# Probability-times-values stage of the attention pipeline: accumulator addressing by phase and placement of its steps in the phase schedule

A Trainium2 kernel in raw Bass, reviewed for correctness before it was run.

## The reference

~~~python
import numpy as np
import jax
import jax.numpy as jnp
def _softmax(x, axis=-1):
    return jax.nn.softmax(x, axis=axis)
def _gelu(x):
    return jax.nn.gelu(x, approximate=True)
def _silu(x):
    return jax.nn.silu(x)
def _sigmoid(x):
    return jax.nn.sigmoid(x)
def _layernorm(x, axis=-1, eps=1e-05):
    m = jnp.mean(x, axis=axis, keepdims=True)
    v = jnp.var(x, axis=axis, keepdims=True)
    return (x - m) / jnp.sqrt(v + eps)
def _scatter_add(tgt, idx, src, axis=0):
    return tgt.at[idx].add(src)
def _segment_sum(src, seg, n):
    return jax.ops.segment_sum(src, seg, n)
kernel_name = 'mk_xattn_ffn_d1_seqx_r8_38d9ca'
def setup_inputs(seed: int=0):
    np.random.seed(seed)
    _w = jnp.asarray
    def _rec_inputs():
        import jax
        import jax.numpy as jnp
        _rk = jax.random.key(seed)
        x = -0.0003929 + 0.9999 * jax.random.normal(jax.random.fold_in(_rk, 1), (8, 256, 256), jnp.float32)
        _lenS = 256 - jax.random.randint(jax.random.fold_in(_rk, 7), (8,), 0, max(1, 256 // 4) + 1, jnp.int32)
        _lenS2 = 1601 - jax.random.randint(jax.random.fold_in(_rk, 8), (8,), 0, max(1, 1601 // 4) + 1, jnp.int32)
        _ctx_2048P = jax.random.normal(jax.random.fold_in(_rk, 11), (8, 16, 256), jnp.float32)
        _ctx_2048c = jax.random.dirichlet(jax.random.fold_in(_rk, 511), 0.3 * jnp.ones((16,), jnp.float32), (8, 1601))
        _ctx_2048t = jnp.einsum('bsk,bkd->bsd', _ctx_2048c, _ctx_2048P)
        _ctx_2048t = _ctx_2048t * jax.lax.rsqrt(jnp.mean(jnp.square(_ctx_2048t)) + 1e-12) * 0.953939
        ctx_2048 = -0.000514642 + 1.00011 * (_ctx_2048t + 0.3 * jax.random.normal(jax.random.fold_in(_rk, 611), (8, 1601, 256), jnp.float32))
        return (x, ctx_2048)
    x, ctx_2048 = _rec_inputs()
    def _L0_xattn_setup():
        import jax, jax.numpy as jnp
        import numpy as np
        FEAT = 256
        G = 16
        DG = FEAT // G
        key = jax.random.key(seed)
        ks = jax.random.split(key, 8)
        bs, N1, N2 = (2, 512, 64)
        s = 1.0 / np.sqrt(FEAT)
        return {'ref_feat': jax.random.normal(ks[0], (bs, N1, FEAT), jnp.float32), 'sup_feat': jax.random.normal(ks[1], (bs, N2, FEAT), jnp.float32), 'W_fc': jax.random.normal(ks[2], (FEAT, FEAT), jnp.float32) * s, 'b_fc': jnp.zeros((FEAT,), jnp.float32), 'W_q': jax.random.normal(ks[3], (FEAT, FEAT), jnp.float32) * s, 'b_q': jnp.zeros((FEAT,), jnp.float32), 'W_k': jax.random.normal(ks[4], (FEAT, FEAT), jnp.float32) * s, 'b_k': jnp.zeros((FEAT,), jnp.float32), 'W_v': jax.random.normal(ks[5], (FEAT, FEAT, 1, 1), jnp.float32) * 0.01, 'b_v': jnp.zeros((FEAT,), jnp.float32)}
    _L0_xattn_all = _L0_xattn_setup()
    _L0_xattn_in = {k: v for k, v in _L0_xattn_all.items() if k in ('W_fc', 'b_fc', 'W_q', 'b_q', 'W_k', 'b_k', 'W_v', 'b_v')}
    del _L0_xattn_all
    def _L0_ffn_setup():
        import jax, jax.numpy as jnp
        import numpy as np
        H, I, E, K = (256, 512, 8, 2)
        B, S = (1, 256)
        def _silu_mul(gu):
            d = gu.shape[-1] // 2
            return jax.nn.silu(gu[..., :d]) * gu[..., d:]
        key = jax.random.key(seed)
        ks = jax.random.split(key, 6)
        w_scale = 0.02
        return {'x': jax.random.normal(ks[0], (B, S, H), jnp.float32), 'gate_w': jax.random.normal(ks[1], (H, E), jnp.float32) * w_scale, 'base_gate_up': jax.random.normal(ks[2], (H, 2 * I), jnp.float32) * w_scale, 'base_down': jax.random.normal(ks[3], (I, H), jnp.float32) * w_scale, 'expert_gate_up': jax.random.normal(ks[4], (E, H, 2 * I), jnp.float32) * w_scale, 'expert_down': jax.random.normal(ks[5], (E, I, H), jnp.float32) * w_scale}
    _L0_ffn_all = _L0_ffn_setup()
    _L0_ffn_in = {k: v for k, v in _L0_ffn_all.items() if k in ('gate_w', 'base_gate_up', 'base_down', 'expert_gate_up', 'expert_down')}
    del _L0_ffn_all
    return {'x': x, 'ctx_2048': ctx_2048, 'L0_xattn_W_fc': _L0_xattn_in['W_fc'], 'L0_xattn_b_fc': _L0_xattn_in['b_fc'], 'L0_xattn_W_q': _L0_xattn_in['W_q'], 'L0_xattn_b_q': _L0_xattn_in['b_q'], 'L0_xattn_W_k': _L0_xattn_in['W_k'], 'L0_xattn_b_k': _L0_xattn_in['b_k'], 'L0_xattn_W_v': _L0_xattn_in['W_v'], 'L0_xattn_b_v': _L0_xattn_in['b_v'], 'L0_ffn_gate_w': _L0_ffn_in['gate_w'], 'L0_ffn_base_gate_up': _L0_ffn_in['base_gate_up'], 'L0_ffn_base_down': _L0_ffn_in['base_down'], 'L0_ffn_expert_gate_up': _L0_ffn_in['expert_gate_up'], 'L0_ffn_expert_down': _L0_ffn_in['expert_down']}
def reference(x, ctx_2048, L0_xattn_W_fc, L0_xattn_b_fc, L0_xattn_W_q, L0_xattn_b_q, L0_xattn_W_k, L0_xattn_b_k, L0_xattn_W_v, L0_xattn_b_v, L0_ffn_gate_w, L0_ffn_base_gate_up, L0_ffn_base_down, L0_ffn_expert_gate_up, L0_ffn_expert_down):
    import jax
    import jax.numpy as jnp
    def _L0_xattn_ref(ref_feat, sup_feat, W_fc, b_fc, W_q, b_q, W_k, b_k, W_v, b_v):
        import jax, jax.numpy as jnp
        import numpy as np
        FEAT = 256
        G = 16
        DG = FEAT // G
        bs, N1, _ = ref_feat.shape
        sup = jax.nn.relu(sup_feat @ W_fc.T + b_fc)
        ref = jax.nn.relu(ref_feat @ W_fc.T + b_fc)
        q = (ref @ W_q.T + b_q).reshape(bs, N1, G, DG)
        k = (sup @ W_k.T + b_k).reshape(bs, -1, G, DG)
        aff = jnp.einsum('bqhd,bkhd->bhqk', q, k) * (1.0 / np.sqrt(DG))
        p = jax.nn.softmax(aff, axis=-1)
        out_h = jnp.einsum('bhqk,bkf->bhqf', p, sup)
        Wv = W_v.reshape(G, DG, FEAT)
        attn = jnp.einsum('bhqf,hjf->bqhj', out_h, Wv).reshape(bs, N1, FEAT) + b_v
        return ref + attn
    def _L0_ffn_ref(x, gate_w, base_gate_up, base_down, expert_gate_up, expert_down):
        import jax, jax.numpy as jnp
        import numpy as np
        H, I, E, K = (256, 512, 8, 2)
        B, S = (1, 256)
        def _silu_mul(gu):
            d = gu.shape[-1] // 2
            return jax.nn.silu(gu[..., :d]) * gu[..., d:]
        base_y = _silu_mul(x @ base_gate_up) @ base_down
        b, s, h = x.shape
        xf = x.reshape(-1, h)
        n = xf.shape[0]
        n_exp = gate_w.shape[1]
        probs = jax.nn.softmax((xf @ gate_w).astype(jnp.float32), axis=-1)
        w, idx = jax.lax.top_k(probs, K)
        w = (w / w.sum(axis=-1, keepdims=True)).astype(x.dtype)
        comb = jnp.zeros((n, n_exp), x.dtype).at[jnp.arange(n)[:, None], idx].add(w)
        out = jnp.zeros_like(xf)
        for e in range(n_exp):
            y = _silu_mul(xf @ expert_gate_up[e]) @ expert_down[e]
            out = out + comb[:, e:e + 1] * y
        return out.reshape(b, s, h) + base_y
    x = x + _L0_xattn_ref(_layernorm(x, axis=-1), ctx_2048, L0_xattn_W_fc, L0_xattn_b_fc, L0_xattn_W_q, L0_xattn_b_q, L0_xattn_W_k, L0_xattn_b_k, L0_xattn_W_v, L0_xattn_b_v)
    x = x + _L0_ffn_ref(_layernorm(x, axis=-1), L0_ffn_gate_w, L0_ffn_base_gate_up, L0_ffn_base_down, L0_ffn_expert_gate_up, L0_ffn_expert_down)
    return x
_drawn_inputs = setup_inputs
def setup_inputs(seed=0):
    import zlib
    import numpy as np
    out = dict(_drawn_inputs(seed))
    spreads = {'L0_xattn_b_fc': (0.0, 0.1),
     'L0_xattn_b_q': (0.0, 0.8),
     'L0_xattn_b_k': (0.0, 0.8),
     'L0_xattn_b_v': (0.0, 0.1)}
    factors = {'L0_xattn_W_q': 8.0,
     'L0_xattn_W_k': 8.0,
     'L0_ffn_gate_w': 4.73,
     'L0_ffn_base_gate_up': 2.917,
     'L0_ffn_base_down': 2.918,
     'L0_ffn_expert_gate_up': 4.088,
     'L0_ffn_expert_down': 4.101}
    for name, (base, spread) in spreads.items():
        noise = np.random.default_rng([zlib.crc32(name.encode()), seed]).standard_normal(out[name].shape)
        drawn = base * np.exp(spread * noise) if base else spread * noise
        out[name] = jnp.asarray(drawn.astype(out[name].dtype))
    for name, factor in factors.items():
        out[name] = (out[name] * factor).astype(out[name].dtype)
    return out
~~~

## The kernel before

This version passed the check below.

Parts that the change does not touch are left out, as marked.

~~~python
from contextlib import ExitStack
import concourse.bass as bass
from concourse import mybir
F32 = mybir.dt.float32
F32R = mybir.dt.float32r
I32 = mybir.dt.int32
U32 = mybir.dt.uint32
ALU = mybir.AluOpType
ACT = mybir.ActivationFunctionType
AX = mybir.AxisListType
P = 128
B = 8
NQ = 256
NK = 1601
D = 256
KC = D // P
H = 16
DH = D // H
PAIRS = H // 2
EPS = 1e-5
QT = NQ // P
KT = -(-NK // P)
GROUPS = 4
GP = PAIRS // GROUPS
GQ = 2 * GP * QT
PHASES = B * GROUPS
VS = DH + 1
GV = 2 * GP * VS
VW = GV + 32 - VS
CHUNKS = [(0, 384, 0), (384, 384, 0), (768, 384, 0), (1151, 450, 1)]
CW = max(w for _, w, _ in CHUNKS)
CT = 4
VALUE_STORES = 2 * len(CHUNKS) + 1
RANGES = [(0, 402), (402, 400), (802, 400), (NK - 400, 400)]
SCORES = len(RANGES) * GQ
BANKS = 3
def key_rows(kt):
    return min(P, NK - kt * P)
def chunk_tiles(c):
    last = KT if c == len(CHUNKS) - 1 else 3 * c + 3
    return [(kt, kt * P - CHUNKS[c][0], key_rows(kt)) for kt in range(3 * c, last)]
STEP = [
    ["p 0", "0 xturn 0", "p 1"],
    ["S", "v 0", "S", "0 xturn 1"],
    ["S"],
    ["S", "S", "v 1", "S", "chi", "S"],
    ["S", "S", "prev 8", "prev 9", "prev 10", "prev 11", "prev 12", "accout", "S", "0 xchi"],
    ["S", "S", "f 0", "S", "S"],
    ["S", "f 1", "S", "S"],
    ["fhi", "S", "out", "V 0", "V 1", "S"],
    ["S", "S", "0 xfc"],
    ["S", "S"],
    ["1 xp", "S", "1 xres", "V 2", "V 3", "V 4", "V 5", "tm", "S"],
    ["S", "S"],
    ["S", "S", "V 6", "V 7", "S", "S", "S"],
]
ORDER = [x for step in STEP for x in step]
AHEAD = ORDER[ORDER.index("tm"):].count("S")
def phase_items():
    items, n = [], AHEAD
    for step in STEP:
        row = []
        for text in step:
            words = text.split()
            g = int(words.pop(0)) if words[0].isdigit() else None
            kind, arg = words[0], int(words[1]) if len(words) > 1 else 0
            if kind == "S":
                kind, arg = ("S1", n) if n < SCORES else ("S2", n - SCORES)
                n += 1
            row.append((g, kind, arg))
        items.append(row)
    assert n == SCORES + AHEAD, n
    return items
ITEMS = phase_items()
NO_BANK = ("chi", "fhi", "xchi", "V", "prev", "accout")
def active(b, g, kind):
    p = GROUPS * b + g
    if kind in ("f", "chi", "fhi"):
        return p + 6 < PHASES
    if kind in ("p", "v"):
        return p + 5 < PHASES
    if kind in ("S1", "tm"):
        return p + 1 < PHASES
    if kind == "S2":
        return p + 2 < PHASES
    if kind[0] == "x":
        return b + 1 < B
    if kind in ("out", "prev", "accout"):
        return p > 0
    return True
def items_of(b, g, s):
    return [(kind, arg) for at, kind, arg in ITEMS[s] if at in (None, g) and active(b, g, kind)]
PRE = [("xturn", 0, 0), ("xturn", 0, 1), ("xchi", 0, 0), ("chi", 0, 0), ("f", 0, 0), ("f", 0, 1), ("chi", 1, 0),
       ("fhi", 0, 0), ("xfc", 0, 0), ("f", 1, 0), ("f", 1, 1), ("chi", 2, 0), ("xp", 0, 0),
       ("p", 0, 0), ("p", 0, 1), ("v", 0, 0), ("v", 0, 1), ("fhi", 1, 0), ("xres", 0, 0),
       ("f", 2, 0), ("f", 2, 1), ("chi", 3, 0), ("p", 1, 0), ("p", 1, 1), ("v", 1, 0), ("v", 1, 1), ("fhi", 2, 0),
       ("f", 3, 0), ("f", 3, 1), ("chi", 4, 0), ("p", 2, 0), ("p", 2, 1), ("v", 2, 0), ("v", 2, 1), ("fhi", 3, 0)]
PRE += [("S", 0, n) for n in range(0, 8)]
PRE += [("f", 4, 0), ("f", 4, 1), ("chi", 5, 0), ("p", 3, 0), ("p", 3, 1), ("v", 3, 0), ("v", 3, 1), ("fhi", 4, 0)]
PRE += [("S", 0, n) for n in range(8, 16)]
PRE += [("f", 5, 0), ("f", 5, 1), ("p", 4, 0), ("p", 4, 1), ("v", 4, 0), ("v", 4, 1), ("fhi", 5, 0)]
PRE += [("S", 0, n) for n in range(16, 32)] + [("S", 1, n) for n in range(AHEAD)] + [("tm", 0, 0)]
FIRST_CHUNKS = 5
class Unit:
# ... lines 105 to 114 left out
PRE_AT = {u: n for n, u in enumerate([u for u in PRE if u[0] not in NO_BANK])}
PRE_UNITS = len(PRE_AT)
BODY_AT, AT_END = {}, PRE_UNITS
for _b in range(B):
    for _g in range(GROUPS):
        for _s in range(KT):
            for _kind, _arg in items_of(_b, _g, _s):
                if _kind not in NO_BANK:
                    BODY_AT[_b, _g, _kind, _arg] = AT_END
                    AT_END += 1
UNITS = BODY_AT[2, 0, "p", 0] - BODY_AT[1, 0, "p", 0]
assert UNITS % BANKS == 0, UNITS
LOOP_TO = 6
# ... lines 128 to 140 left out
def setup(nc, t, x, ctx_t, weights, w_q, b_v):
    with ExitStack() as tmp:
        wraw = tmp.enter_context(nc.sbuf_tensor("wraw", [P, 3, KC, D], F32))
        ones = tmp.enter_context(nc.sbuf_tensor("ones_row", [PAIRS, NK], F32))
        w_in = [tmp.enter_context(nc.semaphore(f"w_in{i}")) for i in range(3)]
        small_in = tmp.enter_context(nc.semaphore("small_in"))
        w_hi_done = tmp.enter_context(nc.semaphore("w_hi_done"))
        w_lo_done = tmp.enter_context(nc.semaphore("w_lo_done"))
        stats_done = tmp.enter_context(nc.semaphore("stats_done"))
        var_done = tmp.enter_context(nc.semaphore("var_done"))
        rstd_done = tmp.enter_context(nc.semaphore("rstd_done"))
        set_done = tmp.enter_context(nc.semaphore("set_done"))
        ones_done = tmp.enter_context(nc.semaphore("ones_done"))
        ones_in = tmp.enter_context(nc.semaphore("ones_in"))
        tokens = x.rearrange("b (t p) d -> p (b t) d", p=P)
        with nc.Block() as block:
# ... lines 157 to 176 left out
            def _(pool):
# ... lines 178 to 180 left out
                pool.affine_select(out=t.ident[:, :], in_=t.ident[:, :], compare_op=ALU.not_equal, fill=1.0,
                                   base=0, pattern=[[-1, P]], channel_multiplier=1).then_inc(set_done, 1)
                pool.memset(t.vst[:, :, :].rearrange("p k (h s) -> p k h s", s=VS)[:, :, :, DH:VS], 1.0)\
                    .then_inc(set_done, 1)
                pool.memset(t.v[:, :, :, GV:VW], 1.0).then_inc(set_done, 1)
# ... lines 186 to 213 left out
def attention(nc, t, x, ctx_t, x1):
    parts_at = nc.dram_tensor("parts_at", [B, 2, D, NK], F32).ap()
    q_at = nc.dram_tensor("q_at", [B, 2, D, NQ], F32).ap()
    v_at = nc.dram_tensor("v_at", [B, P, KT, H * VS], F32).ap()
    with ExitStack() as ctx:
        def sb(name, shape, dt):
            return ctx.enter_context(nc.sbuf_tensor(name, shape, dt))
        def sem(name):
            return ctx.enter_context(nc.semaphore(name))
# ... lines 223 to 232 left out
        xhi = sb("xhi", [P, KC, NQ], F32R)
        xlo = sb("xlo", [P, KC, NQ], F32R)
        xfc = sb("xfc", [P, KC, NQ], F32)
        xparts = sb("xparts", [P, 2, KC, NQ], F32R)
        resx = sb("resx", [P, QT, D], F32)
        res = sb("res", [P, QT, D], F32)
        prob = t.prob
        accsb = sb("accsb", [P, NQ], F32)
        att = accsb[:, 0:P].rearrange("p (q j d) -> p q j d", q=QT, d=DH)
        rec = sb("rec", [P, QT, 4], F32)
        mx = sb("mx", [P, GQ, len(RANGES)], F32)
        mxr = sb("mxr", [P, GQ], F32)
        mrow = sb("mrow", [GQ, P], F32R)
        st = [ctx.enter_context(nc.psum_tensor(f"st{i}", [P, 4 * NQ], F32)) for i in range(2)]
        acc = ctx.enter_context(nc.psum_tensor("acc", [P, 512], F32))
        side = [ctx.enter_context(nc.psum_tensor(f"side{i}", [P, 512], F32)) for i in range(BANKS)]
# ... lines 249 to 266 left out
        pv_done = sem("pv_done")
        acc_out = sem("acc_out")
        rec_done = sem("rec_done")
        x1_ready = sem("x1_ready")
# ... lines 271 to 280 left out
        def known(value):
            return not (isinstance(value, int) and value <= 0)
        def after(eng, s, value):
            if known(value):
                eng.wait_ge(s, value)
# ... lines 286 to 289 left out
        def bank_free(eng, u):
            after(eng, side_free[u.bank], u.free())
        def pe_turn_x(pe, u, b, k):
            pe.wait_ge(xn_done, QT * b + QT)
# ... lines 294 to 297 left out
        def pe_fc_x(pe, u, b):
            pe.wait_ge(xlo_done, b + 1)
            bank_free(pe, u)
            for m in range(KC):
                i = 0
                for k in range(KC):
                    for wt, mov in ((t.whi, xhi), (t.whi, xlo), (t.wlo, xhi)):
                        mm = pe.matmul(side[u.bank][:, m * NQ:(m + 1) * NQ], wt[:, 0, k, m * P:(m + 1) * P],
                                       mov[:, k, :], start=(i == 0), stop=(i == 3 * KC - 1))
                        i += 1
            mm.then_inc(side_full, 1)
        def pe_proj_x(pe, u, u_fc):
            unit_out(pe, u_fc)
            bank_free(pe, u)
            for m in range(KC):
                for k in range(KC):
                    mm = pe.matmul(side[u.bank][:, m * NQ:(m + 1) * NQ], t.wq[:, k, m * P:(m + 1) * P], xfc[:, k, :],
                                   start=(k == 0), stop=(k == KC - 1))
            mm.then_inc(side_full, 1)
# ... lines 317 to 336 left out
        def pe_proj(pe, u, q, c, m):
            pe.wait_ge(lo_f, q + 1)
            pe_half(pe, u, c, m, 1, fhi, flo)
        def pe_val(pe, u, q, c, i):
            pe.wait_ge(lo_f, q + 1)
            bank_free(pe, u)
            for j, (_, o, rows) in enumerate(chunk_tiles(c)[2 * i:2 * i + 2]):
                n = 0
                for k in range(KC):
                    for a, wt in ((fhi, t.whi), (fhi, t.wlo), (flo, t.whi)):
                        mm = pe.matmul(side[u.bank][0:rows, j * D:(j + 1) * D], a[:, k, o:o + rows], wt[:, 2, k, :],
                                       start=(n == 0), stop=(n == 3 * KC - 1))
                        n += 1
            mm.then_inc(side_full, 1)
        def pe_stack_in(pe, b, g):
            pe.wait_ge(kst_in[g], 48 * (b if g < 2 else b + 1))
            pe.wait_ge(qst_in[g], 96 * (b + 1))
        def pe_score(pe, u, g, n):
            bank_free(pe, u)
            r, hq = divmod(n, GQ)
            o, w = RANGES[r]
            pair, col = GP * g + hq // 4, hq % 4
            pe.matmul(side[u.bank][:, 0:w], t.qst[0:96, pair, col * P:(col + 1) * P], t.kst[0:96, pair, o:o + w],
                      start=True, stop=True).then_inc(side_full, 1)
        def pe_turn_max(pe, u, p):
            pe.wait_ge(mx_done, p + 1)
            bank_free(pe, u)
            pe.transpose(side[u.bank][0:GQ, 0:P], mxr[:, :], t.ident[:, :]).then_inc(side_full, 1)
        def pe_out(pe, u, p):
            pe.wait_ge(acc_out, p + 1)
            bank_free(pe, u)
            for q in range(QT):
                mm = pe.transpose(side[u.bank][:, q * P:(q + 1) * P], accsb[:, q * P:(q + 1) * P], t.ident[:, :])
            mm.then_inc(side_full, 1)
        def pe_transposed_scores(pe, p, g, s):
            if s == 0:
                pe.wait_ge(row_in, 16 * (p + 1))
            after(pe, exp_done, KT * p + s - 1)
            rows, into = key_rows(s), st[(KT * g + s) % 2]
            for i in range(GP):
                mm = pe.matmul(into[0:rows, i * 2 * NQ:(i + 1) * 2 * NQ],
                               t.kst[0:97, GP * g + i, s * P:s * P + rows],
                               t.qst[0:97, GP * g + i, :], start=True, stop=True)
            mm.then_inc(st_full, 1)
        def pe_values(pe, p, b, g, kt):
            rows = key_rows(kt)
            pe.wait_ge(exp_done, KT * p + kt + 1)
            if kt == 0:
                pe.wait_ge(v_in[g], 32 * (b + 1))
                after(pe, acc_out, p)
            for j in range(4):
                mm = pe.matmul(acc[32 * j:32 * j + 32, 0:NQ], t.v[0:rows, g, kt, VS * j:VS * j + 32],
                               prob[0:rows, kt, j * NQ:(j + 1) * NQ], start=(kt == 0), stop=(kt == KT - 1))
            mm.then_inc(pv_done, 1)
        def act_exp(act, p, g, s):
            rows = key_rows(s)
            act.wait_ge(st_full, KT * p + s + 1)
            after(act, pv_done, KT * (p - 1) + s + 1)
            act.activation(prob[0:rows, s, :], st[(KT * g + s) % 2][0:rows, :], ACT.Exp,
                           scale=float(DH) ** -0.5).then_inc(exp_done, 1)
        def act_turned_x(act, u, b, k):
            unit_full(act, u)
            after(act, xlo_done, b)
            act.activation(xr[:, k, :], side[u.bank][:, 0:NQ], ACT.Copy).then_inc(side_free[u.bank], 1)
        def act_high_x(act, u_turn):
            for u in u_turn:
                unit_out(act, u)
            act.activation(xhi[:, :, :], xr[:, :, :], ACT.Copy).then_inc(xhi_done, 1)
        def act_fc_x(act, u):
            unit_full(act, u)
            for m in range(KC):
                op = act.activation(xfc[:, m, :], side[u.bank][:, m * NQ:(m + 1) * NQ], ACT.Relu,
                                    bias=t.bias[:, 0, m:m + 1])
            op.then_inc(side_free[u.bank], 1)
        def act_proj_x(act, u, b):
            unit_full(act, u)
            after(act, q_out, 16 * b)
            for m in range(KC):
                op = act.activation(xparts[:, 0, m, :], side[u.bank][:, m * NQ:(m + 1) * NQ], ACT.Identity,
                                    bias=t.bias[:, 1, m:m + 1])
            op.then_inc(xphi_done, 1)
        def act_chunk_high(act, q, c):
            w = CHUNKS[c][1]
            act.wait_ge(raw_in, 16 * (q + 1))
            act.activation(chi[:, :, 0:w], raw[:, :, 0:w], ACT.Copy).then_inc(hi_c, 1)
        def act_fc(act, u, q, c, m):
            w = CHUNKS[c][1]
            unit_full(act, u)
            after(act, lo_f, q)
            act.activation(fc[:, m, 0:w], side[u.bank][:, 0:w], ACT.Relu, bias=t.bias[:, 0, m:m + 1])\
               .then_inc(side_free[u.bank], 1)
        def act_fc_high(act, u_fc, c):
            w = CHUNKS[c][1]
            for u in u_fc:
                unit_out(act, u)
            act.activation(fhi[:, :, 0:w], fc[:, :, 0:w], ACT.Copy).then_inc(hi_f, 1)
        def act_proj(act, u, q, c, m):
            w = CHUNKS[c][1]
            unit_full(act, u)
            after(act, parts_out, 32 * q)
            act.activation(parts[:, 0, m, 0:w], side[u.bank][:, 0:w], ACT.Identity, bias=t.bias[:, 2, m:m + 1])\
               .then_inc(phi_done, 1)
        def act_val(act, u, b, c, i):
            tiles = chunk_tiles(c)[2 * i:2 * i + 2]
            unit_full(act, u)
            after(act, v_out, 16 * (VALUE_STORES * b + 2 * c))
            same = len(tiles) == 2 and tiles[1][2] == P
            for j, k in [(0, 2)] if same else [(j, 1) for j in range(len(tiles))]:
                rows = tiles[j][2]
                dst = vst[0:rows, 2 * i + j:2 * i + j + k, :].rearrange("p k (h s) -> p k h s", s=VS)
                op = act.activation(dst[:, :, :, 0:DH], side[u.bank][0:rows, j * D:(j + k) * D]
                                    .rearrange("p (k h s) -> p k h s", k=k, s=DH), ACT.Copy)
            op.then_inc(side_free[u.bank], 1)
        def act_max_row(act, u, p):
            unit_full(act, u)
            after(act, row_in, 16 * p)
            act.activation(mrow[:, :], side[u.bank][0:GQ, 0:P], ACT.Copy, scale=-1.0)\
               .then_inc(side_free[u.bank], 1)
# ... lines 455 to 458 left out
                dve.tensor_scalar(xn[:, q, :], xin[:, q, :], mean, rstd, ALU.subtract, ALU.mult).then_inc(xn_done, 1)
        def dve_proj_x(dve, u, b):
            dve.wait_ge(xphi_done, b + 1)
            for m in range(KC):
                op = dve.scalar_tensor_tensor(xparts[:, 1, m, :], in0=side[u.bank][:, m * NQ:(m + 1) * NQ],
                                              scalar=t.bias[:, 1, m:m + 1], in1=xparts[:, 0, m, :].bitcast(F32),
                                              op0=ALU.add, op1=ALU.subtract)
            op.then_inc(side_free[u.bank], 1)
        def dve_resid_x(dve, u, b):
            unit_full(dve, u)
            after(dve, res_in, b)
            dve.tensor_tensor(resx[:, :, :], side[u.bank][:, :].rearrange("p (q d) -> p q d", q=QT), xin[:, :, :],
                              ALU.add).then_inc(side_free[u.bank], 1)
        def dve_proj(dve, u, q, c, m):
            w = CHUNKS[c][1]
            dve.wait_ge(phi_done, KC * q + m + 1)
            dve.scalar_tensor_tensor(parts[:, 1, m, 0:w], in0=side[u.bank][:, 0:w], scalar=t.bias[:, 2, m:m + 1],
                                     in1=parts[:, 0, m, 0:w].bitcast(F32), op0=ALU.add, op1=ALU.subtract)\
               .then_inc(side_free[u.bank], 1)
        def dve_score(dve, u, p, n):
            r, hq = divmod(n, GQ)
            if n == 0:
                after(dve, mx_done, p)
            unit_full(dve, u)
            dve.tensor_reduce(mx[:, hq, r:r + 1], side[u.bank][:, 0:RANGES[r][1]], AX.X, ALU.max)\
               .then_inc(side_free[u.bank], 1)
        def dve_max(dve, u_last):
            for u in u_last:
                unit_out(dve, u)
            dve.tensor_reduce(mxr[:, :], mx[:, :, :], AX.X, ALU.max).then_inc(mx_done, 1)
        def dve_acc_out(dve, p):
            dve.wait_ge(pv_done, KT * (p + 1))
            after(dve, x1_ready, p)
            dve.tensor_copy(accsb[:, :], acc[:, 0:NQ]).then_inc(acc_out, 1)
        def dve_out(dve, u, p, b, g):
            unit_full(dve, u)
            o = side[u.bank][:, 0:NQ].rearrange("p (q j s) -> p q j s", q=QT, s=32)
            dve.reciprocal(rec[:, :, :], o[:, :, :, DH]).then_inc(rec_done, 1)
            dve.wait_ge(rec_done, p + 1)
            dve.tensor_tensor(att, o[:, :, :, 0:DH], rec[:, :, :].unsqueeze(3).broadcast_to([P, QT, 4, DH]),
                              ALU.mult).then_inc(side_free[u.bank], 1)
            unit_out(dve, u)
            if g == 0:
                dve.wait_ge(res_in, b + 1)
            r = res[:, :, g * 4 * DH:(g + 1) * 4 * DH]
            dve.tensor_tensor(r, r, att.rearrange("p q j s -> p q (j s)"), ALU.add).then_inc(x1_ready, 1)
        def pool_chunk_low(pool, q, c):
            w = CHUNKS[c][1]
            pool.wait_ge(hi_c, q + 1)
            pool.tensor_tensor(clo[:, :, 0:w], raw[:, :, 0:w], chi[:, :, 0:w].bitcast(F32), ALU.subtract)\
                .then_inc(lo_c, 1)
        def pool_fc_low(pool, q, c):
            w = CHUNKS[c][1]
            pool.wait_ge(hi_f, q + 1)
            pool.tensor_tensor(flo[:, :, 0:w], fc[:, :, 0:w], fhi[:, :, 0:w].bitcast(F32), ALU.subtract)\
                .then_inc(lo_f, 1)
        def pool_low_x(pool, b):
            pool.wait_ge(xhi_done, b + 1)
            pool.tensor_tensor(xlo[:, :, :], xr[:, :, :], xhi[:, :, :].bitcast(F32), ALU.subtract)\
                .then_inc(xlo_done, 1)
        def pool_residual(pool, b, u_resid):
            after(pool, x1_out, 16 * b)
            unit_out(pool, u_resid)
            for q in range(QT):
                op = pool.tensor_tensor(res[:, q, :], resx[:, q, :], t.bv[:, :], ALU.add)
            op.then_inc(res_in, 1)
        def sp_load_x(sp, b, u_resid):
# ... lines 526 to 541 left out
        def sp_store_values(sp, u_val, b, c):
# ... lines 543 to 545 left out
            unit_out(sp, u_val[1])
            for i, (kt, _, rows) in enumerate(tiles[2:]):
                sp.dma_start(v_at[b][0:rows, kt, :], vst[0:rows, 2 + i, :]).then_inc(v_out, 16)
        def rows_of(at, b, part):
            return at[b][part].rearrange("(a r) n -> r a n", r=32)
        def sp_load_queries(sp, b, g):
            if g == 0:
                sp.wait_ge(q_out, 16 * (b + 1))
            pairs = slice(GP * g, GP * g + GP)
            for i, part in enumerate((0, 0, 1)):
                for j in range(2):
                    r = 16 * j
                    sp.dma_start(t.qst[32 * i + r:32 * i + r + 16, pairs, j * NQ:(j + 1) * NQ].bitcast(F32),
                                 rows_of(q_at, b, part)[r:r + 16, pairs, :]).then_inc(qst_in[g], 16)
        def sp_load_keys(sp, b, g, o, end, s):
            pairs = slice(GP * g, GP * g + GP)
            for i, part in ((1, 1), (0, 0), (2, 0)):
                sp.dma_start(t.kst[32 * i:32 * i + 32, pairs, o:end].bitcast(F32),
# ... lines 564 to 569 left out
        def sp_load_values(sp, b, g):
            if g == 0:
                sp.wait_ge(v_out, 16 * VALUE_STORES * (b + 1))
            cols = slice(GV * g, GV * (g + 1))
            rows = key_rows(KT - 1)
            sp.dma_start(t.v[0:rows, g, KT - 1, 0:GV], v_at[b][0:rows, KT - 1, cols]).then_inc(v_in[g], 16)
            sp.dma_start(t.v[:, g, 0:KT - 1, 0:GV], v_at[b][:, 0:KT - 1, cols]).then_inc(v_in[g], 16)
        def sp_max_row(sp, u, g):
            unit_out(sp, u)
# ... lines 579 to 590 left out
        def resid_unit(b, at):
            if at == 0:
                return before_unit(("xres", 0, 0))
            return body_unit(b - 1, at - 1, 1, "xres", 0) if isinstance(b, int) else                 Unit(BODY_AT[1, 1, "xres", 0] - UNITS, b - 1)
        def last_scores(units):
            return list({u.bank: u for u in units}.values())
# ... lines 597 to 600 left out
        with nc.Block() as block:
            @block.sync
            def _(sp):
                for c in (1, 2):
                    sp_load_chunk(sp, c, 0, c)
                sp_store_queries(sp, before_unit(("xp", 0, 0)), 0)
                for g in range(2):
                    sp_load_queries(sp, 0, g)
                for q in range(FIRST_CHUNKS):
# ... lines 610 to 620 left out
                    if c == len(CHUNKS) - 1:
                        sp_load_values(sp, 0, 0)
                sp_load_x(sp, 1, before_unit(("xres", 0, 0)))
                sp_max_row(sp, before_unit(("tm", 0, 0)), 0)
                def body(b, at):
                    for g in range(GROUPS):
# ... lines 627 to 632 left out
                        if g == 2 and at + 2 < B:
                            sp_load_x(sp, b + 2, body_unit(b, at, 1, "xres", 0))
                        if active(at, g, "p"):
                            cb, c = behind(b, g, 5)
# ... lines 637 to 680 left out
            def _(act):
                for kind, q, arg in PRE:
# ... lines 683 to 693 left out
                    elif kind == "f":
                        act_fc(act, before_unit((kind, q, arg)), q, c, arg)
                    elif kind == "fhi":
                        act_fc_high(act, [before_unit(("f", q, m)) for m in range(KC)], c)
                    elif kind == "p":
                        act_proj(act, before_unit((kind, q, arg)), q, c, arg)
                    elif kind == "v":
                        act_val(act, before_unit((kind, q, arg)), b, c, arg)
                    elif kind == "tm":
                        act_max_row(act, before_unit((kind, q, arg)), 0)
                act.wait_ge(rest_var, 1)
                def body(b, at):
                    for g in range(GROUPS):
                        p = GROUPS * b + g
                        for s in range(KT):
                            act_exp(act, p, g, s)
                            for kind, arg in items_of(at, g, s):
                                if kind == "xchi":
                                    act_high_x(act, [body_unit(b, at, g, "xturn", k) for k in range(KC)])
                                elif kind == "chi":
                                    act_chunk_high(act, p + 6, behind(b, g, 6)[1])
                                elif kind == "fhi":
                                    act_fc_high(act, [body_unit(b, at, g, "f", m) for m in range(KC)],
                                                behind(b, g, 6)[1])
                                elif kind == "xturn":
                                    act_turned_x(act, body_unit(b, at, g, kind, arg), b + 1, arg)
                                elif kind == "xfc":
                                    act_fc_x(act, body_unit(b, at, g, kind, arg))
                                elif kind == "xp":
                                    act_proj_x(act, body_unit(b, at, g, kind, arg), b + 1)
                                elif kind == "f":
# ... lines 725 to 727 left out
                                elif kind == "v":
                                    act_val(act, body_unit(b, at, g, kind, arg), *behind(b, g, 5), arg)
                                elif kind == "tm":
                                    act_max_row(act, body_unit(b, at, g, kind, arg), p + 1)
                batches(act, body)
            @block.vector
            def _(dve):
# ... lines 735 to 744 left out
                for kind, q, arg in PRE:
                    if kind == "xp":
                        dve_proj_x(dve, before_unit((kind, q, arg)), 0)
                    elif kind == "xres":
                        dve_resid_x(dve, before_unit((kind, q, arg)), 0)
                    elif kind == "p":
# ... lines 751 to 756 left out
                def body(b, at):
                    for g in range(GROUPS):
                        p = GROUPS * b + g
                        if g == 0 and at + 1 < B:
                            dve_normalise_x(dve, b + 1)
                        for s in range(KT):
                            for kind, arg in items_of(at, g, s):
                                if kind == "xp":
                                    dve_proj_x(dve, body_unit(b, at, g, kind, arg), b + 1)
                                elif kind == "xres":
                                    dve_resid_x(dve, body_unit(b, at, g, kind, arg), b + 1)
                                elif kind == "p":
                                    dve_proj(dve, body_unit(b, at, g, kind, arg), p + 5, behind(b, g, 5)[1], arg)
                                elif kind in ("S1", "S2"):
                                    dve_score(dve, body_unit(b, at, g, kind, arg), p + int(kind[1]), arg)
                                    if arg == SCORES - 1:
                                        dve_max(dve, body_scores(b, at, g))
                                elif kind == "accout":
                                    dve_acc_out(dve, p - 1)
                                elif kind == "out":
# ... lines 777 to 781 left out
            def _(pe):
                for kind, q, arg in PRE:
# ... lines 784 to 786 left out
                    elif kind == "xfc":
                        pe_fc_x(pe, before_unit((kind, q, arg)), 0)
                    elif kind == "xp":
                        pe_proj_x(pe, before_unit((kind, q, arg)), before_unit(("xfc", 0, 0)))
                    elif kind == "xres":
                        pe_resid_x(pe, before_unit((kind, q, arg)))
                    elif kind == "f":
# ... lines 794 to 798 left out
                    elif kind == "S":
# ... lines 800 to 805 left out
                        pe_score(pe, before_unit((kind, q, arg)), q, arg)
                    elif kind == "tm":
                        pe_turn_max(pe, before_unit((kind, q, arg)), 0)
                def body(b, at):
                    for g in range(GROUPS):
                        p = GROUPS * b + g
                        for s in range(KT):
                            pe_transposed_scores(pe, p, g, s)
                            for kind, arg in items_of(at, g, s):
                                if kind == "V":
                                    pe_values(pe, p, b, g, arg)
                                elif kind == "prev":
                                    pe_values(pe, p - 1, *before(b, g), arg)
                                elif kind == "xturn":
                                    pe_turn_x(pe, body_unit(b, at, g, kind, arg), b + 1, arg)
                                elif kind == "xfc":
                                    pe_fc_x(pe, body_unit(b, at, g, kind, arg), b + 1)
                                elif kind == "xp":
                                    pe_proj_x(pe, body_unit(b, at, g, kind, arg), body_unit(b, at, 0, "xfc", 0))
                                elif kind == "xres":
                                    pe_resid_x(pe, body_unit(b, at, g, kind, arg))
                                elif kind == "f":
                                    pe_fc(pe, body_unit(b, at, g, kind, arg), p + 6, behind(b, g, 6)[1], arg)
                                elif kind == "p":
                                    pe_proj(pe, body_unit(b, at, g, kind, arg), p + 5, behind(b, g, 5)[1], arg)
                                elif kind == "v":
                                    pe_val(pe, body_unit(b, at, g, kind, arg), p + 5, behind(b, g, 5)[1], arg)
                                elif kind in ("S1", "S2"):
                                    ahead = behind(b, g, 1 if kind == "S1" else 2)
                                    if kind == "S2" and arg == 0:
                                        pe_stack_in(pe, *ahead)
                                    pe_score(pe, body_unit(b, at, g, kind, arg), ahead[1], arg)
                                elif kind == "tm":
                                    pe_turn_max(pe, body_unit(b, at, g, kind, arg), p + 1)
                                elif kind == "out":
                                    pe_out(pe, body_unit(b, at, g, kind, arg), p - 1)
                batches(pe, body)
                for kt in range(8, KT):
                    pe_values(pe, PHASES - 1, B - 1, GROUPS - 1, kt)
                pe_out(pe, Unit(AT_END), PHASES - 1)
I = 512
E = 8
TOP = 2
FT = I // P
N = B * NQ
T = N // P
TW = 512
TC = N // TW
TQ = TW // P
POOL_TC = 1
SLOT_TILES = -(-(TOP * N // P + E - 1) // 4) * 4
RING = 4
ROUNDS = SLOT_TILES // RING
ROW = D + 2
WE = KC * 2 * I + FT * D
WD = KC * 2 * I
def ffn(nc, ident, x1, gate_w, gate_up, down, out):
    slot_x = nc.dram_tensor("slot_x", [SLOT_TILES * P, ROW], F32).ap()
    part = nc.dram_tensor("part", [TOP * N + SLOT_TILES * P, D], F32).ap()
    with ExitStack() as ctx:
        def sb(name, shape, dt=F32):
            return ctx.enter_context(nc.sbuf_tensor(name, shape, dt))
        def sem(name):
            return ctx.enter_context(nc.semaphore(name))
        def bank(name):
            return ctx.enter_context(nc.psum_tensor(name, [P, 512], F32))
        y = sb("y", [P, T, D])
        rows = sb("rows", [P, T, ROW])
        xnt = sb("xnt", [P, KC, N])
        wall = sb("wall", [P, E * WE])
        wb = sb("wb", [P, WE])
# ... lines 877 to 968 left out
        sum_done = sem("sum_done")
        def after(eng, s, value, first):
            if not first:
                eng.wait_ge(s, value)
# ... lines 973 to 1002 left out
        with nc.Block() as block:
# ... lines 1004 to 1041 left out
            def _(pool):
# ... lines 1043 to 1063 left out
                for k in range(TOP):
                    pool.wait_ge(routed, 1)
                    if k > 0:
                        pool.wait_ge(rows_out, 16 * T * k)
                    pool.tensor_copy(rows[:, :, D:D + 1], weight[:, :, k:k + 1]).then_inc(rows_ready, 1)
                    pool.tensor_copy(rows[:, :, D + 1:D + 2].bitcast(U32), goal[:, :, k:k + 1]).then_inc(rows_ready, 1)
                    pool.wait_ge(rows_ready, 2 * k + 2)
                    for i in range(T):
                        pool.indirect_dma_start(
                            out=slot_x, out_offset=bass.IndirectOffsetOnAxis(ap=slots[:, i, k:k + 1], axis=0),
                            in_=rows[:, i, :], in_offset=None).then_inc(rows_out, 16)
                def body(i, r, first):
                    pool.wait_ge(yg_done, RING * i + r + 1)
# ... lines 1077 to 1373 left out
def attend(nc, x, ctx_t, w_fc, b_fc, w_q, b_q, w_k, b_k, w_v, b_v, x1, ident):
    with ExitStack() as ctx:
        def sb(name, shape, dt):
            return ctx.enter_context(nc.sbuf_tensor(name, shape, dt))
# ... lines 1378 to 1399 left out
        t.x_rest_in = ctx.enter_context(nc.semaphore("x_rest_in"))
        t.raw_in = ctx.enter_context(nc.semaphore("raw_in"))
        t.xin_in = ctx.enter_context(nc.semaphore("xin_in"))
        setup(nc, t, x, ctx_t, [w_fc, w_k, w_v], w_q, b_v)
        attention(nc, t, x, ctx_t, x1)
def program(nc, x, ctx_t, w_fc, b_fc, w_q, b_q, w_k, b_k, w_v, b_v, gate_w, gate_up, down, out):
    x1 = nc.dram_tensor("x1", [B, NQ, D], F32).ap()
    with nc.sbuf_tensor("ident", [P, P], F32) as ident:
        attend(nc, x, ctx_t, w_fc, b_fc, w_q, b_q, w_k, b_k, w_v, b_v, x1, ident)
        ffn(nc, ident, x1, gate_w, gate_up, down, out)
def kernel(**inputs):
# ... lines 1411 to 1426 left out
    ins = [nc.dram_tensor(n, v.shape, mybir.dt.from_np(v.dtype), kind="ExternalInput").ap()
           for n, v in arrays.items()]
    out = nc.dram_tensor("out", (B, NQ, D), F32, kind="ExternalOutput").ap()
# ... lines 1430 to 1433 left out
~~~

## The change

The change lets the value matmuls of a new phase begin before the previous phase's accumulator has been copied out. Each phase uses one 256-column half of `acc`, chosen by the parity of `p`, so the TensorEngine only has to wait for the copy of phase `p - 2`. `STEP` then moves `V 0` to `V 2` up to step 4, directly behind the last `prev` tile, and finishes nine value tiles inside the phase instead of eight. The aim is to remove the stall on `acc_out` and to spread the TensorEngine work more evenly.

~~~diff
--- before.py
+++ after.py
@@ -43,17 +43,17 @@
     ["p 0", "0 xturn 0", "p 1"],
     ["S", "v 0", "S", "0 xturn 1"],
     ["S"],
     ["S", "S", "v 1", "S", "chi", "S"],
-    ["S", "S", "prev 8", "prev 9", "prev 10", "prev 11", "prev 12", "accout", "S", "0 xchi"],
+    ["S", "S", "prev 9", "prev 10", "prev 11", "prev 12", "accout", "V 0", "V 1", "V 2", "S", "0 xchi"],
     ["S", "S", "f 0", "S", "S"],
     ["S", "f 1", "S", "S"],
-    ["fhi", "S", "out", "V 0", "V 1", "S"],
+    ["fhi", "S", "out", "S"],
     ["S", "S", "0 xfc"],
     ["S", "S"],
-    ["1 xp", "S", "1 xres", "V 2", "V 3", "V 4", "V 5", "tm", "S"],
+    ["1 xp", "S", "1 xres", "V 3", "V 4", "V 5", "V 6", "V 7", "V 8", "tm", "S"],
     ["S", "S"],
-    ["S", "S", "V 6", "V 7", "S", "S", "S"],
+    ["S", "S", "S", "S", "S"],
 ]
 ORDER = [x for step in STEP for x in step]
 AHEAD = ORDER[ORDER.index("tm"):].count("S")
 def phase_items():
@@ -377,16 +377,19 @@
                 mm = pe.matmul(into[0:rows, i * 2 * NQ:(i + 1) * 2 * NQ],
                                t.kst[0:97, GP * g + i, s * P:s * P + rows],
                                t.qst[0:97, GP * g + i, :], start=True, stop=True)
             mm.then_inc(st_full, 1)
+        def acc_half(p):
+            return slice(p % 2 * NQ, p % 2 * NQ + NQ)
         def pe_values(pe, p, b, g, kt):
             rows = key_rows(kt)
             pe.wait_ge(exp_done, KT * p + kt + 1)
             if kt == 0:
                 pe.wait_ge(v_in[g], 32 * (b + 1))
-                after(pe, acc_out, p)
+                after(pe, acc_out, p - 1)
+            into = acc_half(p)
             for j in range(4):
-                mm = pe.matmul(acc[32 * j:32 * j + 32, 0:NQ], t.v[0:rows, g, kt, VS * j:VS * j + 32],
+                mm = pe.matmul(acc[32 * j:32 * j + 32, into], t.v[0:rows, g, kt, VS * j:VS * j + 32],
                                prob[0:rows, kt, j * NQ:(j + 1) * NQ], start=(kt == 0), stop=(kt == KT - 1))
             mm.then_inc(pv_done, 1)
         def act_exp(act, p, g, s):
             rows = key_rows(s)
@@ -488,9 +491,9 @@
             dve.tensor_reduce(mxr[:, :], mx[:, :, :], AX.X, ALU.max).then_inc(mx_done, 1)
         def dve_acc_out(dve, p):
             dve.wait_ge(pv_done, KT * (p + 1))
             after(dve, x1_ready, p)
-            dve.tensor_copy(accsb[:, :], acc[:, 0:NQ]).then_inc(acc_out, 1)
+            dve.tensor_copy(accsb[:, :], acc[:, acc_half(p)]).then_inc(acc_out, 1)
         def dve_out(dve, u, p, b, g):
             unit_full(dve, u)
             o = side[u.bank][:, 0:NQ].rearrange("p (q j s) -> p q j s", q=QT, s=32)
             dve.reciprocal(rec[:, :, :], o[:, :, :, DH]).then_inc(rec_done, 1)
@@ -839,9 +842,9 @@
                                     pe_turn_max(pe, body_unit(b, at, g, kind, arg), p + 1)
                                 elif kind == "out":
                                     pe_out(pe, body_unit(b, at, g, kind, arg), p - 1)
                 batches(pe, body)
-                for kt in range(8, KT):
+                for kt in range(9, KT):
                     pe_values(pe, PHASES - 1, B - 1, GROUPS - 1, kt)
                 pe_out(pe, Unit(AT_END), PHASES - 1)
 I = 512
 E = 8
~~~

## The check

The check is the build for the chip, then a run in the instruction-level simulator with its race detector on. The run must end, and the outputs must be finite and agree with the reference within bounds. The ways it can end:

A. it passes
B. a data race: two accesses to the same memory (SBUF, PSUM or DRAM) that nothing orders, a PSUM bank conflict among them
C. a semaphore race: a wait that different increments can meet, or an increment or clear that is not ordered with a wait and can change what the wait sees
D. deadlock or hang: instructions wait on each other for ever, whether the build finds the cycle, the simulator stops, or the run times out
E. NaN or inf turns up in an output or on the way
F. wrong values: finite, but they differ from the reference by more than the check allows
G. a read of memory that was never written or still holds another tile's data, or an access out of bounds
H. the build refuses the kernel: no space, an operand or instruction that the hardware rules do not allow, or a check of the builder such as low-precision accumulation
I. the chip stops the program with an error

## The review, before the run

**Accumulator `acc` (least trusted).** `acc` is `[P, 512]` F32, which is 2 KiB per partition and exactly one PSUM bank. `st` takes four banks, `side` three and `acc` one, so all eight are in use. The two halves from `acc_half` are therefore disjoint columns of the same bank.

The writer is `pe_values`, on all four quadrants (`acc[32 * j:32 * j + 32, into]`). The reader is `dve_acc_out`, on all 128 partitions. Before the change, `after(pe, acc_out, p)` made `V 0` of phase p wait for the copy of phase p-1. Now it is `after(pe, acc_out, p - 1)`, which only covers phase p-2.

Trace p = 1, step 4:
- PE issues `prev 9` to `prev 12` of phase 0 into columns 0:256, and `pv_done` reaches 13.
- DVE passes `dve.wait_ge(pv_done, KT * (p + 1))` with 13 and starts copying `acc[:, 0:256]`.
- PE goes straight on to `V 0`. `exp_done >= 14` holds already, because the scores of step 4 waited for 16. `acc_out >= 0` is skipped by `known`. With the values loaded, it writes `acc[..., 256:512]`.

Nothing orders that DVE read against the 12 matmuls of `V 0` to `V 2`. The same overlap recurs in every later phase. The Trainium skill's PSUM page says a TensorE write and a VectorE read of one bank and quadrant at the same time collide even at disjoint columns, and that ordering must go by bank and quadrant rather than by address. The new schedule places the two accesses back to back, so the overlap is nearly certain.

**Written bits.** `start=(kt == 0)` clears the bits of the whole bank in each quadrant, including the other half. `prev 12` precedes `V 0` in PE order, so the older group is already complete and its data stays. There is no numeric fault here.

**Half reuse.** Phase p overwrites the half of p-2. `acc_out >= p - 1` means copy p-2 has finished. The address-level reasoning is correct.

**`pv_done` counts.** Each phase adds nine increments in its own steps and four in the next phase's step 4, in tile order, for 13 in all. The tail `range(9, KT)` matches. `act_exp` on `prob` slots 9 to 12 waits for `prev 9` to `prev 12`, which PE reaches at step 4. Slot 8 is now consumed in its own phase.

**`exp_done` waits.** `V 8` at step 10 needs `KT * p + 9`, which the scores of step 10 already require. `V 2` at step 4 needs `KT * p + 3`, also already met.

**Score units and banks.** `V`, `prev` and `accout` are in `NO_BANK`. The order of the bank units is unchanged, and `AHEAD` is still 8 (1 + 2 + 5).

**`accsb`.** `after(dve, x1_ready, p)` and `pe_out`'s wait on `acc_out` are unchanged.

**`t.v` loads.** `V 0` now needs `v_in[g]` at step 4 rather than step 7. The SP order is partly hidden. The visible `sp_load_values(sp, 0, 0)` runs ahead of the body, and a cycle would need SP to wait on something later in the same phase. That is unlikely.

**Symbolic `p`.** If some batches are looped, `b` is not an int there, a case that `isinstance(b, int)` in `resid_unit` provides for. `p % 2 * NQ` would then become a run-time slice bound on a PSUM operand. Elsewhere the code chooses buffers from the static `g`, as in `st[(KT * g + s) % 2]`. Since `GROUPS` is 4, `g % 2` would give the same half statically. If the builder does not take a modulo or a symbolic slice here, the build fails first. This is the second doubtful place.

**Numerics.** The same matmuls are summed in the same order, so rounding is unaffected.

Chances: A 12%, B 66%, C 1%, D 4%, E 1%, F 3%, G 1%, H 11%, I 1%.

Forecast: B.

## The result

The version failed with a data race.

~~~text
PsumBankConflict: PSUM bank conflict (core 0): DVE READ(acc) and the earlier PE WRITE(acc) both use PSUM bank 4, partitions 0-31, and nothing orders them: the earlier instruction is PE instruction #520 and engine DVE is only synchronized with PE instructions through #511. Two engines may not access one 2048-byte PSUM bank within the same 32-partition quadrant at the same time, reads included and whether or not their bytes overlap (here partitions 0-31 on PE and 0-127 on DVE): the bank is one single-ported RAM per partition and the hardware does not arbitrate. On trn2 the NEFF runs to completion and NRT reports TRAINIUM_NC_ERROR_TYPE_PSUM_COLLISION (NRT_EXEC_COMPLETED_WITH_ERR, code 1004), a colliding read can return corrupted data and a colliding Activation or DVE write is mostly dropped; measured for every pairing of a PE write, an Activation read or write and a DVE read or write in one block, clean across quadrants and across banks. Order the two with a semaphore wait, or put them on different banks. (neuron-cc's scheduler fences such pairs, in a pass concourse does not run; Tile serializes the accesses to each PSUM bank.)
Prior Instruction I-6818 :  PE Matmult wait:S[exp_done]>=16 out=[dt.float32@acc_set+256:[[512, 32], [1, 256]]] in=[dt.float32@prob_set+2048:[[13312, 128], [1, 256]], dt.float32@v_set+1245:[[4316, 128], [1, 32]]] start_tensor_calc=False stop_tensor_calc=False tile_size=(128, 32) tile_position=(0, 0) 
Current Instruction I-3583 : DVE TensorCopy wait:S[pv_done]>=13 out=[dt.float32@accsb_set:[[256, 128], [1, 256]]] in=[dt.float32@acc_set:[[512, 128], [1, 256]]]  update:S[acc_out]++1
~~~

## The repair

A later version passed the same check. Against the failing version:

~~~diff
--- before.py
+++ after.py
@@ -38,27 +38,27 @@
     return min(P, NK - kt * P)
 def chunk_tiles(c):
     last = KT if c == len(CHUNKS) - 1 else 3 * c + 3
     return [(kt, kt * P - CHUNKS[c][0], key_rows(kt)) for kt in range(3 * c, last)]
 STEP = [
     ["p 0", "0 xturn 0", "p 1"],
     ["S", "v 0", "S", "0 xturn 1"],
     ["S"],
     ["S", "S", "v 1", "S", "chi", "S"],
-    ["S", "S", "prev 9", "prev 10", "prev 11", "prev 12", "accout", "V 0", "V 1", "V 2", "S", "0 xchi"],
+    ["S", "S", "prev 9", "prev 10", "prev 11", "prev 12", "accout", "S", "0 xchi"],
     ["S", "S", "f 0", "S", "S"],
     ["S", "f 1", "S", "S"],
     ["fhi", "S", "out", "S"],
-    ["S", "S", "0 xfc"],
+    ["S", "V 0", "V 1", "V 2", "V 3", "V 4", "S", "0 xfc"],
     ["S", "S"],
-    ["1 xp", "S", "1 xres", "V 3", "V 4", "V 5", "V 6", "V 7", "V 8", "tm", "S"],
+    ["1 xp", "S", "1 xres", "tm", "S"],
     ["S", "S"],
-    ["S", "S", "S", "S", "S"],
+    ["S", "S", "V 5", "V 6", "V 7", "V 8", "S", "S", "S"],
 ]
 ORDER = [x for step in STEP for x in step]
 AHEAD = ORDER[ORDER.index("tm"):].count("S")
 def phase_items():
     items, n = [], AHEAD
     for step in STEP:
         row = []
         for text in step:
             words = text.split()
@@ -372,29 +372,26 @@
             if s == 0:
                 pe.wait_ge(row_in, 16 * (p + 1))
             after(pe, exp_done, KT * p + s - 1)
             rows, into = key_rows(s), st[(KT * g + s) % 2]
             for i in range(GP):
                 mm = pe.matmul(into[0:rows, i * 2 * NQ:(i + 1) * 2 * NQ],
                                t.kst[0:97, GP * g + i, s * P:s * P + rows],
                                t.qst[0:97, GP * g + i, :], start=True, stop=True)
             mm.then_inc(st_full, 1)
-        def acc_half(p):
-            return slice(p % 2 * NQ, p % 2 * NQ + NQ)
         def pe_values(pe, p, b, g, kt):
             rows = key_rows(kt)
             pe.wait_ge(exp_done, KT * p + kt + 1)
             if kt == 0:
                 pe.wait_ge(v_in[g], 32 * (b + 1))
-                after(pe, acc_out, p - 1)
-            into = acc_half(p)
+                after(pe, acc_out, p)
             for j in range(4):
-                mm = pe.matmul(acc[32 * j:32 * j + 32, into], t.v[0:rows, g, kt, VS * j:VS * j + 32],
+                mm = pe.matmul(acc[32 * j:32 * j + 32, 0:NQ], t.v[0:rows, g, kt, VS * j:VS * j + 32],
                                prob[0:rows, kt, j * NQ:(j + 1) * NQ], start=(kt == 0), stop=(kt == KT - 1))
             mm.then_inc(pv_done, 1)
         def act_exp(act, p, g, s):
             rows = key_rows(s)
             act.wait_ge(st_full, KT * p + s + 1)
             after(act, pv_done, KT * (p - 1) + s + 1)
             act.activation(prob[0:rows, s, :], st[(KT * g + s) % 2][0:rows, :], ACT.Exp,
                            scale=float(DH) ** -0.5).then_inc(exp_done, 1)
         def act_turned_x(act, u, b, k):
@@ -486,19 +483,19 @@
             dve.tensor_reduce(mx[:, hq, r:r + 1], side[u.bank][:, 0:RANGES[r][1]], AX.X, ALU.max)\
                .then_inc(side_free[u.bank], 1)
         def dve_max(dve, u_last):
             for u in u_last:
                 unit_out(dve, u)
             dve.tensor_reduce(mxr[:, :], mx[:, :, :], AX.X, ALU.max).then_inc(mx_done, 1)
         def dve_acc_out(dve, p):
             dve.wait_ge(pv_done, KT * (p + 1))
             after(dve, x1_ready, p)
-            dve.tensor_copy(accsb[:, :], acc[:, acc_half(p)]).then_inc(acc_out, 1)
+            dve.tensor_copy(accsb[:, :], acc[:, 0:NQ]).then_inc(acc_out, 1)
         def dve_out(dve, u, p, b, g):
             unit_full(dve, u)
             o = side[u.bank][:, 0:NQ].rearrange("p (q j s) -> p q j s", q=QT, s=32)
             dve.reciprocal(rec[:, :, :], o[:, :, :, DH]).then_inc(rec_done, 1)
             dve.wait_ge(rec_done, p + 1)
             dve.tensor_tensor(att, o[:, :, :, 0:DH], rec[:, :, :].unsqueeze(3).broadcast_to([P, QT, 4, DH]),
                               ALU.mult).then_inc(side_free[u.bank], 1)
             unit_out(dve, u)
             if g == 0:
~~~

## Which parts matter

Each of these was run through the same check:

- only the part of the repair at lines 388 to 391 (from `after(pe, acc_out, p - 1)`) of the failing version: read memory that it had not written, or went out of bounds ("RuntimeError: Attempt to read data for psum tensor acc (id: 3) accessed memory that's uninitialized")
- only the part of the repair at lines 495 to 495 (from `dve.tensor_copy(accsb[:, :], acc[:, acc_half(p)]).then_inc(acc_out, 1)`) of the failing version: failed with a data race, as before
- the repair without its part at lines 381 to 382 (from `def acc_half(p):`) of the failing version: passed the check

## Why

**The fault.** `acc` is `[P, 512]` in F32, which is 2048 bytes per partition, so both halves of `acc_half` lie in one PSUM bank. The two `st` tensors take two banks each, so `acc` is bank 4, as the message says. The change orders the halves as if each were a buffer of its own. `after(pe, acc_out, p - 1)` holds `V 0` of phase p only for the copy of phase p-2, so the copy of phase p-1 may run while PE writes the other half.

The new `STEP` also removes a second guard. Before the change, `out` stood ahead of `V 0` in step 7. There `pe_out(p - 1)` executes `pe.wait_ge(acc_out, p + 1)`, which comes to `acc_out >= p`. With `V 0` to `V 2` in step 4, PE reaches them before that wait.

**How the message arises.** The DVE copy waits `pv_done >= 13`. By `KT * (p + 1)` this is `dve_acc_out(dve, 0)`, run in phase 1 and reading columns 0:256.

The PE write waits `exp_done >= 16`. By `KT * p + kt + 1` with p = 1, this is kt = 2. Its operands agree:
- The prob offset 2048 is 2 * 1024, so kt = 2 and j = 0.
- The `t.v` offset 1245 is 13 * 83 + 2 * 83, so g = 1, kt = 2 and j = 0.
- The output starts at column 256.

So the write is the first matmul of `V 2` in phase 1, on partitions 0-31. In that phase the new wait is `acc_out >= 0`, which constrains nothing. DVE is synchronised through PE #511. That fits the last matmul of `prev 12`, followed by four matmuls each for `V 0` and `V 1` and then #520.

**What the repair does.** It does three things that matter:
- `after(pe, acc_out, p)` puts every write of phase p after the copy of phase p-1. This is a real ordering edge.
- `V 0` moves to step 8, behind `out` in step 7, so PE has already passed `acc_out >= p` when it reaches `V 0`. This orders the same pair a second time.
- The matmul and the copy both go back to columns 0:NQ. These two lines must change together.

Either of the first two should order the pair by itself. Together they cure the fault rather than silence the check.

**What the runs of parts decide.** The DVE line alone fails with the race as before, so the read address was never the cause. Lines 388 to 391 alone restore the wait and write only columns 0:256, but `dve_acc_out` still reads columns 256:512 for the copy of an odd phase. That is the uninitialised read of `acc`. If the detector checks while the run proceeds, that version had already passed the copy of phase 0, so the wait would suffice there; the runs do not show when it checks. Leaving the unused `acc_half` in place passes, so its removal has nothing to do with the fault.

**Smallest cure.** Change only `after(pe, acc_out, p - 1)` back to `after(pe, acc_out, p)`, keeping both halves and the new `STEP` (not run). PE would then stall behind `accout` in step 4. No cycle is visible: `accout` needs `prev 12`, which precedes `V 0` on PE, and `x1_ready`, which DVE raised itself in the phase before.

**Not settled.** No run shows the `STEP` change alone, the repair without it, or the wait line alone. The report covers one pair; that later phases collide too follows from the code.

## On a chip

Yes, if the copy and the matmuls overlap in time. The Trainium skill's PSUM page reports that a TensorE write and a VectorE read of one bank and quadrant raise `PSUM_COLLISION` (status 1004) even at disjoint columns, and that the colliding read mostly returns wrong data, here the attention sums copied into `accsb`. The tool message names the same error and says that such a read can return corrupted data; this kernel was not run on a chip.

## The review in hindsight

The review was right, and named the tensor, the engines and the phase. The deciding step was to size `acc` first ("exactly one PSUM bank") and then put p = 1 into the new wait: "`acc_out >= 0` is skipped by `known`". It judged the pair by bank and quadrant rather than by column, and separated this from "Half reuse", where the address-level reasoning does hold.

One omission: it laid the lost order on the wait alone. In the old schedule `out` preceded `V 0` in step 7, so `pe_out` already made PE wait for `acc_out >= p`. Moving `V 0` above `out` removed that guard as well, and the `STEP` lists show it.

The second doubt, a slice bound computed from `p % 2`, did not matter: the build accepted it and the run reached the simulator, where it stopped at the copy made in phase 1, so the halves chosen in later phases were not tried.

## What to carry to other kernels

When one PSUM tensor is split into halves for double buffering, work out its bytes per partition before relaxing any wait: two halves of a 2 KiB bank are still one bank, and a TensorE write to one half must be ordered against a VectorE read of the other where both touch the same 32-partition quadrant. Put the first trips' numbers into the new wait, since an offset of one more phase can turn it into a wait for zero. When a step moves earlier in an engine's program, list the waits it used to follow, because one of them may have been ordering it. Change the writer's and the reader's addresses together: putting back the writer's alone, with its wait, led to a read of unwritten PSUM here.
